# A change to a kernel

A Trainium2 kernel in raw Bass. Each change is traced through the code before it is run; then its result is given, and at the end why.

## The inputs

From the reference program:

~~~python
kernel_name = 'mk_seq_preln_d2_jaxref_r8_1d0784'
~~~

The reference program's inputs, by name, type and shape:

~~~text
L0_attn_x: float32 [2, 1024, 128]
L0_attn_Wq: float32 [128, 128]
L0_attn_Wk: float32 [128, 128]
L0_attn_Wv: float32 [128, 128]
L0_attn_Wo: float32 [128, 128]
L0_attn_W_gamma: float32 [16]
L0_attn_b_gamma: float32 [16]
L0_attn_W_lambda: float32 [16]
L0_attn_b_lambda: float32 [16]
L0_ffn_router_w: float32 [16, 128]
L0_ffn_bias: float32 [16]
L0_ffn_gate_w: float32 [16, 128, 128]
L0_ffn_up_w: float32 [16, 128, 128]
L0_ffn_down_w: float32 [16, 128, 128]
L0_ffn_sh_gate_w: float32 [128, 256]
L0_ffn_sh_up_w: float32 [128, 256]
L0_ffn_sh_down_w: float32 [256, 128]
L1_attn_A: float32 [128, 128]
L1_attn_B: float32 [128, 128]
L1_attn_C: float32 [128, 128]
L1_attn_gamma: float32 [128]
L1_attn_beta: float32 [128]
L1_ffn_q_w: float32 [128, 128]
L1_ffn_q_b: float32 [128]
L1_ffn_k_w: float32 [128, 64]
L1_ffn_k_b: float32 [64]
L1_ffn_v_w: float32 [128, 64]
L1_ffn_v_b: float32 [64]
L1_ffn_o_w: float32 [128, 128]
L1_ffn_o_b: float32 [128]
L1_ffn_router_w: float32 [128, 8]
L1_ffn_router_b: float32 [8]
L1_ffn_w1: float32 [8, 128, 256]
L1_ffn_b1: float32 [8, 256]
L1_ffn_w2: float32 [8, 256, 128]
L1_ffn_b2: float32 [8, 128]
~~~

## The kernel

This version passes the check below. Parts that the changes do not touch are left out, as marked.

~~~python
from contextlib import ExitStack
import concourse.bass as bass
from concourse import mybir
F32 = mybir.dt.float32
I32 = mybir.dt.int32
F16 = mybir.dt.float16
BF16 = mybir.dt.bfloat16
ALU = mybir.AluOpType
ACT = mybir.ActivationFunctionType
AX = mybir.AxisListType.X
B, T, D = 2, 1024, 128
P = 128
NT = B * T // P
TB = T // P
CH = 512
NC = B * T // CH
H1, DK = 16, 8
E0, NG, TKG, K0, NSH = 16, 4, 2, 4, 2
WR = 4
SEG = 256
SEGS = T // SEG
H3, KPH = 16, 4
LAT = H3 * KPH
E1, TOPK = 8, 2
HG = 4
NHG = H3 // HG
# ... lines 27 to 32 stand in the diff
    def __call__(self, ins):
        self.n += 1
        ins.then_inc(self.sem, 1)
        self.eng.wait_ge(self.sem, self.base + self.n)
        return ins
def rsqrt(nc, link, y, x, t):
    link(nc.vector.tensor_scalar(y.bitcast(I32), x.bitcast(I32), 1, None, ALU.logical_shift_right))
    link(nc.vector.tensor_scalar(y.bitcast(I32), y.bitcast(I32), -1.0, RSQRT_SEED, ALU.mult, ALU.add))
    for _ in range(3):
        link(nc.vector.tensor_tensor(t, y, y, ALU.mult))
        link(nc.vector.scalar_tensor_tensor(out=t, in0=x, scalar=-0.5, in1=t, op0=ALU.mult, op1=ALU.mult))
        link(nc.vector.scalar_tensor_tensor(out=y, in0=t, scalar=1.5, in1=y, op0=ALU.add, op1=ALU.mult))
def ln_moments(nc, link, stats, small):
    mean, rstd, dif, cv = (small[:, k, :] for k in range(4))
    nc.vector.tensor_tensor(dif, stats[:, :, 1], stats[:, :, 4], ALU.subtract)
    nc.vector.tensor_tensor(mean, stats[:, :, 1], stats[:, :, 4], ALU.add)
    link(nc.vector.tensor_tensor(cv, stats[:, :, 2], stats[:, :, 5], ALU.add))
    nc.vector.tensor_scalar(mean, mean, 0.5, None, ALU.mult)
    nc.vector.tensor_scalar(cv, cv, 1.0 / D, LN_EPS, ALU.mult, ALU.add)
    link(nc.vector.tensor_tensor(dif, dif, dif, ALU.mult))
    link(nc.vector.scalar_tensor_tensor(out=cv, in0=dif, scalar=0.25, in1=cv, op0=ALU.mult, op1=ALU.add))
    rsqrt(nc, link, rstd, cv, dif)
def layer_norm(nc, link, dst, src, stats, small, done, n=NT):
    for i in range(n):
        ins = nc.vector.bn_stats(stats[:, i, :], src[:, i, :])
    link(ins)
    ln_moments(nc, link, stats, small)
    for i in range(n):
        nc.vector.tensor_scalar(dst[:, i, :], src[:, i, :], small[:, 0, i:i + 1], small[:, 1, i:i + 1],
                                ALU.subtract, ALU.mult).then_inc(done, 1)
def seg_tiles(c):
    n = SEG // P
    return [b * TB + c * n + q for b in range(B) for q in range(n)]
def build(nc, a, out, stage):
    ctx = ExitStack()
    with ctx:
        def sb(name, shape, dt=F32):
            return ctx.enter_context(nc.sbuf_tensor(name, shape, dt))
        def sem(name):
            return ctx.enter_context(nc.semaphore(name))
        banks = ctx.enter_context(nc.psum_tensor("banks", [P, 8, 512], F32))
        ps = [banks[:, i, :] for i in range(8)]
        m = {
            "x": sb("x", [P, NT, D]), "xn": sb("xn", [P, NT, D]), "xT": sb("xT", [P, B * T]),
            "stats": sb("stats", [P, NT, 6]), "small": sb("small", [P, 4, NT]),
            "ident": sb("ident", [P, P]), "banks": banks,
        }
        g = {"ld_x": [sem(f"ld_x{i}") for i in range(NC)], "ld_id": sem("ld_id")}
        with ExitStack() as own:
            gated_recurrence(nc, own, a, m, g, ps)
        with ExitStack() as both:
            m["wt"] = both.enter_context(nc.sbuf_tensor("wt", [P, WR, 3, D], F32))
            m["comb"] = both.enter_context(nc.sbuf_tensor("comb", [P, NT, E0], F32))
            if stage >= 2:
                with ExitStack() as own:
                    grouped_experts(nc, own, a, m, g, ps)
            if stage >= 3:
                with ExitStack() as own:
                    gelu_recurrence(nc, own, a, m, g, ps)
        if stage >= 4:
            with ExitStack() as own:
                attention_experts(nc, own, a, m, g, ps)
        stored = sem("stored")
        with nc.Block() as block:
            @block.sync
            def _(sp):
                o = out.rearrange("b (i p) d -> p (b i) d", p=P)
                for c in range(NC):
                    sp.dma_start(o[:, 4 * c:4 * c + 4, :], m["x"][:, 4 * c:4 * c + 4, :]).then_inc(stored, 16)
                sp.wait_ge(stored, 16 * NC)
def scoped(nc, own):
    def sb(name, shape, dt=F32):
        return own.enter_context(nc.sbuf_tensor(name, shape, dt))
    def sem(name):
        return own.enter_context(nc.semaphore(name))
    return sb, sem
def gated_recurrence(nc, own, a, m, g, ps):
    sb, sem = scoped(nc, own)
    x, xn, xT, stats, small, ident = (m[k] for k in ("x", "xn", "xT", "stats", "small", "ident"))
    wT = sb("wT", [P, 3, D])
    wk_rep = sb("wk_rep", [P, DK, P])
    wo_rep = sb("wo_rep", [P, DK, D])
    par = sb("par", [P, 4, H1])
    qT = sb("qT", [P, B * T])
# ... lines 117 to 127 left out
    ld_w, ld_p, ld_o = sem("a_ld_w"), sem("a_ld_p"), sem("a_ld_o")
# ... lines 129 to 137 left out
    with nc.Block() as block:
        @block.sync
        def _(sp):
            xin = a["x"].rearrange("b (i p) d -> p (b i) d", p=P)
            for c in range(NC):
                sp.dma_start(x[:, 4 * c:4 * c + 4, :], xin[:, 4 * c:4 * c + 4, :]).then_inc(g["ld_x"][c], 16)
            for k, name in enumerate(("W_gamma", "b_gamma", "W_lambda", "b_lambda")):
                src = a[name].rearrange("(o h) -> o h", o=1)
                sp.dma_start(par[:, k, :], src.broadcast_to([P, H1])).then_inc(ld_p, 16)
        @block.scalar
        def _(act):
            act.dma_start(ident[:], a["ident"]).then_inc(g["ld_id"], 16)
            for k, name in enumerate(("WkT", "WqT", "WvT")):
                act.dma_start(wT[:, (1, 0, 2)[k], :], a[name]).then_inc(ld_w, 16)
# ... lines 152 to 154 left out
            for c in range(NC):
                act.wait_ge(xT_ps, 4 * c + 4)
                nc.scalar.copy(xT[:, CH * c:CH * c + CH], ps[c][:]).then_inc(xT_done, 1)
# ... lines 158 to 161 left out
            for c in range(NC):
                for k, dst in enumerate((qT, vT)):
                    act.wait_ge(proj, 2 * c + k + 1)
                    nc.scalar.copy(dst[:, CH * c:CH * c + CH], ps[4 + (2 * c + k) % 4][:]).then_inc(proj_out, 1)
# ... lines 166 to 169 left out
            nc.scalar.copy(rho_x[:].rearrange("p i (h v) -> p (i h) v", v=DK), spread(gat[:, 2])).then_inc(rho_spread, 1)
            for c in range(NC):
                act.wait_ge(exp_ps, 2 * c + 1)
                nc.scalar.copy(rhoE[:, CH * c:CH * c + CH], ps[2 * (c % 2)][:]).then_inc(rho_out, 1)
        @block.gpsimd
        def _(pool):
            pool.wait_ge(ld_w, 48)
            for j in range(DK):
                src = wT[:, 1, j::DK].rearrange("p (h o) -> p h o", o=1).broadcast_to([P, H1, DK])
                nc.gpsimd.tensor_copy(wk_rep[:, j, :].rearrange("p (h v) -> p h v", v=DK), src).then_inc(rep, 1)
# ... lines 180 to 190 left out
        def _(pe):
            pe.wait_ge(g["ld_id"], 16)
            for i in range(NT):
                pe.wait_ge(xn_done, i + 1)
                nc.tensor.transpose(ps[i // 4][:, P * (i % 4):P * (i % 4) + P], xn[:, i, :], ident[:]).then_inc(xT_ps, 1)
            pe.wait_ge(ld_w, 48)
# ... lines 197 to 208 left out
            for c in range(NC):
# ... lines 210 to 215 left out
                for k in range(2):
                    for i in range(4):
                        mm = nc.tensor.transpose(ps[2 * (c % 2) + k][:, P * i:P * i + P],
                                                 (rho_x, g_x)[k][:, 4 * c + i, :], ident[:])
                    mm.then_inc(exp_ps, 1)
# ... lines 221 to 225 left out
            def key_column(n):
                if n >= 2:
                    pe.wait_ge(w_done, n - 1)
                for h in range(2):
                    c = T * (n // DK) + CH * h
                    mm = nc.tensor.matmul(ps[2 * (n % 2) + h][:], wk_rep[:, n % DK, :], xT[:, c:c + CH],
                                          start=True, stop=True)
                mm.then_inc(k_ps, 1)
            key_column(0)
            for n in range(B * DK):
# ... lines 236 to 239 left out
                for i in range(TB):
                    mm = nc.tensor.matmul(ps[4 + 2 * b + i // 4][:, P * (i % 4):P * (i % 4) + P],
                                          qS[:, n % 2, P * i:P * i + P], wo_rep[:, j, :],
                                          start=(j == 0 and i % 4 == 0), stop=(j == DK - 1), skip_group_check=True)
                mm.then_inc(o_ps, 1)
        @block.vector
        def _(ve):
# ... lines 247 to 250 left out
            for c in range(NC):
# ... lines 252 to 254 left out
                nc.vector.tensor_reduce(s2[:, 4 * c:4 * c + 4, :],
                                        ksq[:, 4 * c:4 * c + 4, :].rearrange("p i (h j) -> p i h j", j=DK),
                                        AX, ALU.add).then_inc(s_done, 1)
# ... lines 258 to 266 left out
            for k in range(2):
                link(nc.vector.tensor_tensor(gat[:, k], s1[:], bc(2 * k), ALU.mult))
                ins = nc.vector.tensor_tensor(gat[:, k], gat[:, k], bc(2 * k + 1), ALU.add)
                if k == 0:
                    link(ins)
            ins.then_inc(z_done, 1)
# ... lines 273 to 286 left out
            for n in range(B * DK):
                b = n // DK
                ve.wait_ge(k_ps, n + 1)
                for h in range(2):
                    ins = nc.vector.tensor_tensor(w[:, n % 2, CH * h:CH * h + CH],
                                                  uT[:, T * b + CH * h:T * b + CH * h + CH],
                                                  ps[2 * (n % 2) + h][:], ALU.mult)
                ins.then_inc(w_done, 1)
# ... lines 295 to 297 left out
                nc.vector.tensor_tensor_scan(S[:, n % 2, :], rhoE[:, T * b:T * b + T], w[:, n % 2, :], 0.0,
                                             ALU.mult, ALU.add).then_inc(S_done, 1)
            for b in range(B):
                ve.wait_ge(o_ps, DK * (b + 1))
                for h in range(2):
                    i = TB * b + 4 * h
                    xs = x[:, i:i + 4, :].rearrange("p i d -> p (i d)")
                    nc.vector.tensor_tensor(xs, xs, ps[4 + 2 * b + h][:], ALU.add)
def turn_tiles(nc, eng, ps, src, ident, ready, turned, first=0):
    for i in range(first, first + NT):
        eng.wait_ge(ready, i + 1)
        nc.tensor.transpose(ps[i // 4][:, P * (i % 4):P * (i % 4) + P], src[:, i, :], ident[:]).then_inc(turned, 1)
def grouped_experts(nc, own, a, m, g, ps):
    sb, sem = scoped(nc, own)
    x, xn, xT, stats, small, ident = (m[k] for k in ("x", "xn", "xT", "stats", "small", "ident"))
    wt, comb = m["wt"], m["comb"]
    wsh = sb("b_wsh", [P, NSH, 3, D])
    rw = sb("b_rw", [P, E0])
# ... lines 316 to 323 left out
    tot = sb("b_tot", [P, NT])
    th = sb("b_th", [P, 2, CH])
    act_ = sb("b_act", [P, 2, CH])
    ld_c, ld_s, ld_w = sem("b_ld_c"), sem("b_ld_s"), [sem(f"b_ld_w{j}") for j in range(WR)]
    dve, xn_done, xT_ps, xT_done = sem("b_dve"), sem("b_xn"), sem("b_xT_ps"), sem("b_xT")
    logit, esig = sem("b_logit"), sem("b_esig")
    h_ps, u_ps, th_done, hu_done, y_ps, acc_done = (sem("b_" + n) for n in ("h", "u", "th", "hu", "y", "acc"))
    gtmp = sem("b_gtmp")
    SHARED = NSH * NC
    first = xT[:].rearrange("p (b t) -> p b t", b=B)[:, :, 0:SEG]
    with nc.Block() as block:
        @block.sync
        def _(sp):
            sp.dma_start(rw[:], a["router0"]).then_inc(ld_c, 16)
            sp.dma_start(bias[:], a["bias0"].rearrange("(o e) -> o e", o=1).broadcast_to([P, E0])).then_inc(ld_c, 16)
            sp.dma_start(low_e[:].rearrange("p i j -> p (i j)"),
                         a["low_e"].rearrange("(o e) -> o e", o=1).broadcast_to([P, E0 * E0])).then_inc(ld_c, 16)
            sp.dma_start(low_g[:].rearrange("p i j -> p (i j)"),
                         a["low_g"].rearrange("(o e) -> o e", o=1).broadcast_to([P, NG * NG])).then_inc(ld_c, 16)
            for k in range(NSH):
                sp.dma_start(wsh[:, k].rearrange("p m c -> p (m c)"), a["moe0"][E0 + k]).then_inc(ld_s, 16)
            w = a["moe0"][0:E0].rearrange("(f k) r c -> k f r c", k=WR)
            for j in range(WR):
                sp.dma_start(wt[:, j].rearrange("p m c -> p (m c)"), w[j, 0]).then_inc(ld_w[j], 16)
            with nc.sync.Fori(1, E0 // WR) as f:
                for j in range(WR):
                    sp.wait_ge(y_ps, f * WR + (SHARED - WR + j + 1))
                    sp.dma_start(wt[:, j].rearrange("p m c -> p (m c)"),
                                 w[j, bass.ds(f, 1)].rearrange("o r c -> r (o c)")).then_inc(ld_w[j], 16)
        @block.scalar
        def _(act):
            for c in range(NC):
                act.wait_ge(xT_ps, 4 * c + 4)
                nc.scalar.copy(xT[:, CH * c:CH * c + CH], ps[c][:]).then_inc(xT_done, 1)
# ... lines 358 to 361 left out
            def half_tanh(n, k):
                act.wait_ge(h_ps, n + 1)
# ... lines 364 to 369 left out
        def _(pe):
            turn_tiles(nc, pe, ps, xn, ident, xn_done, xT_ps)
            pe.wait_ge(ld_c, 64)
            pe.wait_ge(xT_done, NC)
            for i in range(NT):
                mm = nc.tensor.matmul(ps[4][:, E0 * i:E0 * i + E0], xT[:, P * i:P * i + P], rw[:], start=True, stop=True)
            mm.then_inc(logit, 1)
            pe.wait_ge(esig, 1)
            def up(n, k, w, cols):
                pe.wait_ge(hu_done, n + 1)
                nc.tensor.matmul(ps[k][:], w[:, 0, :], cols, start=True, stop=True).then_inc(h_ps, 1)
                nc.tensor.matmul(ps[2 + k][:], w[:, 1, :], cols, start=True, stop=True).then_inc(u_ps, 1)
            def down(n, k, w):
                pe.wait_ge(hu_done, n + 3)
                pe.wait_ge(acc_done, n + 1)
                for i in range(4):
                    mm = nc.tensor.matmul(ps[4 + k][:, P * i:P * i + P], act_[:, k, P * i:P * i + P],
                                          w[:, 2, :], start=True, stop=True)
                mm.then_inc(y_ps, 1)
# ... lines 389 to 394 left out
            pe.wait_ge(ld_w[0], 16)
            up(SHARED, 0, wt[:, 0], first)
            down(SHARED - 1, 1, wsh[:, NSH - 1])
            with nc.tensor.Fori(0, E0 // WR - 1) as f:
                for j in range(WR):
                    nxt = (j + 1) % WR
                    pe.wait_ge(ld_w[nxt], f * 16 + (16 if j + 1 < WR else 32))
                    up(f * WR + (SHARED + j + 1), (j + 1) % 2, wt[:, nxt], first)
                    down(f * WR + (SHARED + j), j % 2, wt[:, j])
            for j in range(WR):
                n = SHARED + E0 - WR + j
                if j + 1 < WR:
                    pe.wait_ge(ld_w[j + 1], 16 * (E0 // WR))
# ... lines 408 to 410 left out
        def _(ve):
            link = Chain(ve, dve)
            nc.vector.memset(tot[:], 0.0).then_inc(hu_done, 2)
            nc.vector.memset(rk[:], 0.0).then_inc(acc_done, 2)
# ... lines 415 to 446 left out
            def silu(n, k):
                ve.wait_ge(th_done, n + 1)
                nc.vector.scalar_tensor_tensor(out=act_[:, k, :], in0=th[:, k, :], scalar=1.0, in1=ps[k][:],
                                               op0=ALU.add, op1=ALU.mult).then_inc(gtmp, 1)
# ... lines 451 to 453 left out
            def accumulate(n, k, tiles, weight):
                ve.wait_ge(y_ps, n + 1)
                ve.wait_ge(acc_done, n + 2)
                for q, i in enumerate(tiles):
                    ins = nc.vector.scalar_tensor_tensor(out=x[:, i, :], in0=ps[4 + k][:, P * q:P * q + P],
                                                         scalar=weight(i), in1=x[:, i, :], op0=ALU.mult, op1=ALU.add)
                ins.then_inc(acc_done, 1)
            def shared(n):
                accumulate(n, n % 2, range(4 * (n % NC), 4 * (n % NC) + 4), lambda i: 0.5)
            def expert(n, k, e):
                accumulate(n, k, seg_tiles(0), lambda i: comb[:, i, bass.ds(e, 1)])
# ... lines 465 to 477 left out
def ranks(nc, link, out, val, scratch, low, n):
# ... lines 479 to 481 left out
    own = val.rearrange("p t (i o) -> p t i o", o=1).broadcast_to([P, NT, n, n])
# ... lines 483 to 488 left out
def gelu_recurrence(nc, own, a, m, g, ps):
    sb, sem = scoped(nc, own)
    x, xn, xT, stats, small, ident = (m[k] for k in ("x", "xn", "xT", "stats", "small", "ident"))
    wt, comb = m["wt"], m["comb"]
# ... lines 493 to 496 left out
    GATE, TANH, UP, GATED, HIDDEN, DOWN, ADD = 0, 2, 4, 3, 7, 10, 12
# ... lines 498 to 513 left out
    ld_a, ld_w = sem("c_lda"), [sem(f"c_ld_w{j}") for j in range(WR)]
# ... lines 515 to 519 left out
    y_ps, nrm = sem("c_y"), sem("c_nrm")
# ... lines 521 to 527 left out
    with nc.Block() as block:
        @block.sync
        def _(sp):
            for k, name in enumerate(("AT", "BT", "CT")):
                sp.dma_start(wABC[:, k, :], a[name]).then_inc(ld_a, 16)
            for k, name in enumerate(("gamma", "beta")):
                sp.dma_start(gb[:, k, :], a[name].rearrange("(o e) -> o e", o=1).broadcast_to([P, D])).then_inc(ld_a, 16)
            w = a["moe0"][0:E0].rearrange("(f k) r c -> k f r c", k=WR)
            with nc.sync.Fori(0, SEGS - 1) as c:
                with nc.sync.Fori(0, E0 // WR) as f:
                    for j in range(WR):
                        sp.wait_ge(down_ps, c * (4 * E0) + f * (4 * WR) + 4 * (j + 1))
                        sp.dma_start(wt[:, j].rearrange("p m c -> p (m c)"),
                                     w[j, bass.ds(f, 1)].rearrange("o r c -> r (o c)")).then_inc(ld_w[j], 16)
        @block.scalar
        def _(act):
            nc.scalar.preload_act_table(ACT.Gelu)
            def chunk(c, beside):
                act.wait_ge(nxT_ps, c + 1)
                nc.scalar.copy(nxT[:].rearrange("p b t -> p (b t)"), ps[0][:]).then_inc(nxT_done, 1)
# ... lines 548 to 584 left out
        def _(pe):
# ... lines 586 to 591 left out
            def beside_step(s, c, r, tiles):
                j, w = s // SLOT, s % SLOT
                before = tiles + 4 * j
                if GATE <= w < GATE + 4 or UP <= w < UP + 4:
                    up = w >= UP
                    i = w % 4
                    if w == GATE:
                        pe.wait_ge(ld_w[j], c * (16 * (E0 // WR)) + r * 16 + 16)
# ... lines 600 to 602 left out
                    nc.tensor.matmul(ps[2 * up + i // 2][:, P * (i % 2):P * (i % 2) + P], wt[:, j, int(up), :],
                                     xT[:, bass.ds(t, P)], start=True, stop=True).then_inc(up_ps if up else gate_ps, 1)
# ... lines 605 to 609 left out
            def chunk(c, beside):
                for i in range(4):
                    pe.wait_ge(nx_done, c * 4 + (i + 1))
                    mm = nc.tensor.transpose(ps[0][:, P * i:P * i + P], nx[:, i, :], ident[:])
                mm.then_inc(nxT_ps, 1)
# ... lines 615 to 634 left out
            pe.wait_ge(kept, T // HALF + 2)
            for i in range(NT):
                hp = hall[:].rearrange("p b t -> p (b t)")[:, P * i:P * i + P]
                nc.tensor.matmul(ps[i // 4][:, P * (i % 4):P * (i % 4) + P], hp, wABC[:, 2, :],
                                 start=True, stop=True).then_inc(y_ps, 1)
        @block.vector
        def _(ve):
# ... lines 642 to 647 left out
            def norm(n, link, tiles):
                for i in range(4):
                    ins = nc.vector.bn_stats(stats4[:, i, :], tiles[i])
                link(ins)
# ... lines 652 to 664 left out
            def beside_step(s, c, r, tiles):
                j, w = s // SLOT, s % SLOT
                before = tiles + 4 * j
                if GATED <= w < GATED + 4:
                    i = w - GATED
                    ve.wait_ge(th_done, before + (2 * (i // 2) + 2))
                    nc.vector.scalar_tensor_tensor(out=hid[:, i, :], in0=th[:, i, :], scalar=1.0,
                                                   in1=ps[i // 2][:, P * (i % 2):P * (i % 2) + P],
                                                   op0=ALU.add, op1=ALU.mult).then_inc(gated, 1)
                elif HIDDEN <= w < HIDDEN + 4:
# ... lines 675 to 679 left out
                elif ADD <= w < ADD + 4:
# ... lines 681 to 684 left out
                    nc.vector.scalar_tensor_tensor(out=xc[:, i, :], in0=ps[i // 2][:, P * (i % 2):P * (i % 2) + P],
                                                   scalar=cc[:, i, bass.ds(r * WR + j, 1)], in1=xc[:, i, :],
                                                   op0=ALU.mult, op1=ALU.add).then_inc(added, 1)
            def chunk(c, beside):
                with nc.vector.Fori(0, ROUNDS) as r:
                    steps = c * SEG + r * RING
                    tiles = c * (4 * E0) + r * (4 * WR)
                    for s in range(RING):
                        ve.wait_ge(hf_done, steps + (s + 1))
                        nc.vector.tensor_tensor(h2[:, s, :], hf[:, s, :], h1[:, s, :], ALU.subtract).then_inc(h2_done, 1)
                        if beside:
                            beside_step(s, c, r, tiles)
                if beside:
# ... lines 698 to 701 left out
            ve.wait_ge(xc_in, 3 * (SEGS - 1))
            for i in range(NT):
                ve.wait_ge(y_ps, i + 1 if i % 4 else i + 4)
                ins = nc.vector.bn_stats(stats[:, i, :], ps[i // 4][:, P * (i % 4):P * (i % 4) + P])
            link(ins)
            ln_moments(nc, link, stats, small)
            for i in range(NT):
                ins = nc.vector.tensor_scalar(xn[:, i, :], ps[i // 4][:, P * (i % 4):P * (i % 4) + P],
                                              small[:, 0, i:i + 1], small[:, 1, i:i + 1], ALU.subtract, ALU.mult)
            link(ins)
            whole = lambda k: gb[:, k, :].rearrange("p (o e) -> p o e", o=1).broadcast_to([P, NT, D])
            link(nc.vector.tensor_tensor(xn[:], xn[:], whole(0), ALU.mult))
            link(nc.vector.tensor_tensor(xn[:], xn[:], whole(1), ALU.add))
# ... lines 715 to 724 stand in the diff
GROUPS = B * NHG
UNITS = HG * TB
AHEAD = 8
PIECES = 4
PIECE = T // PIECES
NM = 1 + 2 * PARTS
TURN_AT = 6
MAX_AT = UNITS - 2
READ = 2 * PIECES
def selections():
    import numpy as np
    sel = np.zeros((2, H3, KPH, NHG, 2, PARTS, HG, 32), np.float32)
    for h in range(H3):
        for t, parts in enumerate(TERMS):
            for side in range(2):
# ... lines 740 to 749 stand in the diff
    col = sb("d_col", [P, 3 + HG])
    vb = sb("d_vb", [P, LAT])
    sel = sb("d_sel", [P, NHG, 2, PARTS, P], BF16)
    idb = sb("d_idb", [P, P], BF16)
    qk = sb("d_qk", [P, B * T])
    part = sb("d_part", [P, PARTS, B * T], BF16)
    vall = sb("d_vall", [P, GROUPS, TB, HG, KPH])
    vs = sb("d_vs", [P, 2, TB, HG, 32])
    rows = sb("d_rows", [P, 2, GROUPS, T], BF16)
    km = sb("d_km", [P, 2, HG, T], BF16)
    qh = sb("d_qh", [P, 2, HG, T], BF16)
    qm = sb("d_qm", [P, 2, T], BF16)
    mx = sb("d_mx", [P, 2, TB, HG])
# ... lines 763 to 765 left out
    ex = sb("d_ex", [P, NE, T])
    ot = sb("d_ot", [P, T])
    rs = sb("d_rs", [P, TB, HG])
    ao = sb("d_ao", [P, NT, LAT])
    aoT = xT[0:LAT]
    ld_c, dve, xn_done, xT_ps, xT_done = (sem("d_" + n) for n in ("ldc", "dve", "xn", "xT_ps", "xT"))
    qk_ps, qk_done, split, v_ps, v_done, hs_in = (sem("d_" + n) for n in ("qk_ps", "qk", "split", "v_ps", "v", "hs"))
    r_ps, r_out, km_done, qh_done, vs_done = (sem("d_" + n) for n in ("r_ps", "r_out", "km", "qh", "vs"))
    s_ps, s_max, qm_ps, qm_out = (sem("d_" + n) for n in ("s_ps", "smax", "qm_ps", "qm_out"))
    e_ps, e_done, pv, ot_done, ot_ps, ao_done = (sem("d_" + n) for n in ("e_ps", "e", "pv", "ot", "ot_ps", "ao"))
    aoT_ps, aoT_done, mla_ps, fin = (sem("d_" + n) for n in ("aoT_ps", "aoT", "mla_ps", "fin"))
    ready, mdve, rs_done = sem("d_ready"), sem("d_mdve"), sem("d_rs")
    aov = ao[:].rearrange("p (b s) (g c) -> p b g s c", b=B, g=NHG)
# ... lines 779 to 785 stand in the diff
        with engine.Fori(1, GROUPS // 2 - 1) as f:
            for k in range(2):
                body(f * 2 + k, k, True, 2)
        body(GROUPS - 2, 0, True, 1)
        body(GROUPS - 1, 1, True, 0)
    with nc.Block() as block:
        @block.sync
        def _(sp):
            sp.dma_start(wqk[:], a["wqk"]).then_inc(ld_c, 16)
            sp.dma_start(wv[:], a["wv1"]).then_inc(ld_c, 16)
            sp.dma_start(wo[:], a["wo1"]).then_inc(ld_c, 16)
            sp.dma_start(col[:, 0:1], a["bqk"].rearrange("(p o) -> p o", o=1)).then_inc(ld_c, 16)
            sp.dma_start(col[:, 1:2], a["ob1"].rearrange("(p o) -> p o", o=1)).then_inc(ld_c, 16)
            sp.dma_start(col[:, 2:3 + HG], a["rows"]).then_inc(ld_c, 16)
# ... lines 800 to 805 stand in the diff
            for c in range(NC):
                act.wait_ge(xT_ps, 4 * c + 4)
                nc.scalar.copy(xT[:, CH * c:CH * c + CH], ps[c][:]).then_inc(xT_done, 1)
            act.wait_ge(ld_c, LOADS)
            for c in range(NC):
                act.wait_ge(qk_ps, c + 1)
                nc.scalar.activation(qk[:, CH * c:CH * c + CH], ps[4 + c][:], ACT.Identity, bias=col[:, 0:1]).then_inc(qk_done, 1)
            nc.scalar.preload_act_table(ACT.Exp)
            for i, (n, side, h) in enumerate(SPREADS):
                act.wait_ge(r_ps, i + 1)
                dst = rows[:, side, n, CH * h:CH * h + CH]
                if side:
                    nc.scalar.activation(dst, bank_of(i)[:], ACT.Identity, bias=col[:, 2:3]).then_inc(r_out, 1)
                else:
                    nc.scalar.copy(dst, bank_of(i)[:]).then_inc(r_out, 1)
            def q_rows(n, k, h):
                act.wait_ge(qm_ps, n * 2 + (h + 1))
                nc.scalar.copy(qm[:, k, CH * h:CH * h + CH], ps[h][:]).then_inc(qm_out, 1)
            def take_outputs(n, h):
                act.wait_ge(pv, n * (TB * PIECES) + (READ + (TB - 1) * PIECES + 2 * (h + 1)))
                nc.scalar.copy(ot[:, CH * h:CH * h + CH], ps[6 + h][:]).then_inc(ot_done, 1)
            def group(n, k, before, after):
                for u in range(UNITS):
                    if after and u >= MAX_AT:
# ... lines 830 to 833 left out
                    nc.scalar.activation(ex[:, u % NE, :], banks[:, 2 + 2 * (u % 2):4 + 2 * (u % 2), :].rearrange("p k c -> p (k c)"),
                                         ACT.Exp, scale=0.5).then_inc(e_done, 1)
                    if before and u in (2, 3):
                        if before is not FIRST:
# ... lines 838 to 844 left out
            for c in range(NC):
                act.wait_ge(aoT_ps, 4 * c + 4)
                nc.scalar.copy(aoT[:, CH * c:CH * c + CH], ps[c][0:LAT, :]).then_inc(aoT_done, 1)
            for c in range(NC):
                act.wait_ge(mla_ps, c + 1)
                nc.scalar.activation(mla[:, CH * c:CH * c + CH], ps[4 + c][:], ACT.Identity, bias=col[:, 1:2]).then_inc(fin, 1)
        @block.gpsimd
        def _(pool):
# ... lines 853 to 855 left out
            nc.gpsimd.tensor_tensor(x[:], x[:], xn[:], ALU.add).then_inc(hs_in, 1)
            def one_head_rows(dst, side, n, done):
                for hh in range(HG):
                    src = rows[:, side, bass.ds(n, 1), :].rearrange("p o t -> p (o t)")
                    nc.gpsimd.tensor_tensor(dst[:, hh, :], src, col[:, 3 + hh:4 + hh].broadcast_to([P, T]), ALU.mult).then_inc(done, 1)
            def values_of(n, k):
                src = vall[:, bass.ds(n, 1)].rearrange("p o s h k -> p (o s) h k")
                nc.gpsimd.tensor_copy(vs[:, k, :, :, 0:KPH], src).then_inc(vs_done, 1)
            pool.wait_ge(ld_c, LOADS)
# ... lines 865 to 868 left out
            pool.wait_ge(v_done, B)
# ... lines 870 to 880 left out
            with nc.gpsimd.Fori(0, GROUPS // 2 - 1) as f:
# ... lines 882 to 885 left out
        def _(pe):
            turn_tiles(nc, pe, ps, xn, ident, xn_done, xT_ps)
            pe.wait_ge(ld_c, LOADS)
            for c in range(NC):
                pe.wait_ge(xT_done, c + 1)
                nc.tensor.matmul(ps[4 + c][:], wqk[:], xT[:, CH * c:CH * c + CH], start=True, stop=True).then_inc(qk_ps, 1)
# ... lines 892 to 895 left out
            def spread(i):
# ... lines 897 to 900 left out
                for k in range(PARTS):
                    if i < 4:
                        pe.wait_ge(split, PARTS * (c // CH) + k + 1)
                    mm = nc.tensor.matmul(bank_of(i)[:], sel[:, n % NHG, side, k, :], part[:, k, c:c + CH],
                                          start=(k == 0), stop=(k == PARTS - 1))
                mm.then_inc(r_ps, 1)
# ... lines 907 to 922 left out
            def q_and_max(n, h, seen):
# ... lines 924 to 927 left out
                for i in range(4):
                    mm = nc.tensor.matmul(ps[h][:, P * i:P * i + P], mrow[:, 4 * h + i].rearrange("p h c -> p (h c)"), idb[:],
                                          start=False, stop=True, skip_group_check=True)
                mm.then_inc(qm_ps, 1)
            def weights(n, k, u, before):
# ... lines 933 to 935 left out
                for h in range(2):
                    mm = nc.tensor.matmul(ps[2 + 2 * (u % 2) + h][:], km[:, k, hh, P * tt:P * tt + P],
                                          qm[:, k, CH * h:CH * h + CH], start=True, stop=True)
                mm.then_inc(e_ps, 1)
            def values(n, k, v):
# ... lines 941 to 944 left out
                for hh in range(HG):
                    mm = nc.tensor.matmul(ps[6 + c // CH][32 * hh:32 * hh + 32, c % CH:c % CH + PIECE], vs[:, k, tt, hh, :],
# ... lines 947 to 949 left out
                mm.then_inc(pv, 1)
# ... lines 951 to 960 left out
            def turn_outputs(n, h, seen):
                pe.wait_ge(ot_done, n * 2 + (h + 1))
                pe.wait_ge(s_max, seen)
                for i in range(TB // 2):
                    mm = nc.tensor.transpose(ps[h][:, P * i:P * i + P], ot[:, CH * h + P * i:CH * h + P * i + P], ident[:])
                mm.then_inc(ot_ps, 1)
            def group(n, k, before, after):
                for u in range(UNITS):
# ... lines 969 to 978 left out
                    at = u - (TURN_AT if turns else MAX_AT)
# ... lines 980 to 993 left out
                    if turns:
                        pe.wait_ge(ao_done, n * 2 + (at - 1))
                    else:
                        pe.wait_ge(qm_out, n * 2 + (3 + at))
# ... lines 998 to 1001 left out
            pe.wait_ge(v_done, B)
# ... lines 1003 to 1023 left out
            for i in range(NT):
                nc.tensor.transpose(ps[i // 4][0:LAT, P * (i % 4):P * (i % 4) + P], ao[:, i, :], ident[:]).then_inc(aoT_ps, 1)
            for c in range(NC):
                pe.wait_ge(aoT_done, c + 1)
                nc.tensor.matmul(ps[4 + c][:], wo[:], aoT[:, CH * c:CH * c + CH], start=True, stop=True).then_inc(mla_ps, 1)
        @block.vector
        def _(ve):
# ... lines 1031 to 1033 left out
            for c in range(NC):
                ve.wait_ge(qk_done, c + 1)
                at = slice(CH * c, CH * c + CH)
                for k in range(PARTS):
                    nc.vector.tensor_copy(part[:, k, at], qk[:, at]).then_inc(split, 1)
                    if k < PARTS - 1:
                        ve.wait_ge(split, PARTS * c + k + 1)
                        link(nc.vector.tensor_tensor(qk[:, at], qk[:, at], part[:, k, at], ALU.subtract))
                if c == 0:
                    ve.wait_ge(ld_c, LOADS)
                    for b in range(B):
                        ve.wait_ge(v_ps, NT)
                        nc.vector.tensor_tensor(vall[:, NHG * b:NHG * b + NHG].rearrange("p g s h k -> p s g (h k)"),
                                                ps[b][:].rearrange("p (s g e) -> p s g e", s=TB, g=NHG),
                                                vb[:].rearrange("p (o g e) -> p o g e", o=1, g=NHG).broadcast_to([P, TB, NHG, HG * KPH]),
                                                ALU.add).then_inc(v_done, 1)
# ... lines 1050 to 1057 left out
            def maximum_beside(n, u, after, h, place):
                if u + AHEAD < UNITS:
                    if after >= 1:
                        maximum(n + 1, u + AHEAD, h, place)
                elif after >= 2:
                    maximum(n + 2, u + AHEAD - UNITS, h, place)
            def maxima_to_rows(n, step):
                part_of = lambda p: mrow[:, :, :, MAX_ROW + p]
                if step == 0:
                    ve.wait_ge(s_max, n * (2 * UNITS) + 2 * UNITS)
                    ins = nc.vector.tensor_tensor(mtop[:], mx[:, 0], mx[:, 1], ALU.max)
                else:
                    ve.wait_ge(mdve, n * NM + step)
                    if step == 1:
                        ins = nc.vector.tensor_scalar(mtop[:], mtop[:], -1.0, None, ALU.mult)
                    elif step % 2 == 0:
                        ins = nc.vector.tensor_copy(part_of(step // 2 - 1), mtop[:])
                    else:
                        ins = nc.vector.tensor_tensor(mtop[:], mtop[:], part_of(step // 2 - 1), ALU.subtract)
                ins.then_inc(mdve, 1)
                if step == 0:
                    ve.wait_ge(mdve, n * NM + 1)
            def outputs(n, h):
# ... lines 1081 to 1085 left out
                dst = aov[:, bass.ds(n // NHG, 1), bass.ds(n % NHG, 1), 4 * h:4 * h + 4, :]
                nc.vector.tensor_tensor(dst.rearrange("p a c s (q k) -> p (a c s) q k", q=HG), o[:, :, :, 0:KPH],
                                        r.rearrange("p s (q o) -> p s q o", o=1).broadcast_to([P, 4, HG, KPH]),
                                        ALU.mult).then_inc(ao_done, 1)
            def group(n, k, before, after):
                for u in range(UNITS):
                    if after and 0 <= u + AHEAD - UNITS < NM:
                        maxima_to_rows(n + 1, u + AHEAD - UNITS)
                    swapped = (before and u == TURN_AT) or (after and u == MAX_AT)
                    for place, h in enumerate((1, 0) if swapped else (0, 1)):
                        if before and place == 1 and TURN_AT <= u < TURN_AT + 2:
                            outputs(n - 1, u - TURN_AT)
                        maximum_beside(n, u, after, h, place)
            ve.wait_ge(ready, 1)
            for u in range(UNITS):
                for h in range(2):
                    maximum(0, u, h, h)
            for step in range(NM):
                maxima_to_rows(0, step)
            for u in range(AHEAD):
                for h in range(2):
                    maximum(1, u, h, h)
# ... lines 1108 to 1145 stand in the diff
                    sp.dma_start(wt[:, k].rearrange("p m c -> p (m c)"),
                                 w[k, bass.ds(f, 1)].rearrange("o r c -> r (o c)")).then_inc(ld_w[k], 16)
        @block.scalar
        def _(act):
# ... lines 1150 to 1220 stand in the diff
            link(nc.vector.tensor_tensor(pr[:], ps[6][:, 0:NT * E1].rearrange("p (i e) -> p i e", e=E1),
                                         rb[:].rearrange("p (o e) -> p o e", o=1).broadcast_to([P, NT, E1]), ALU.add))
            link(nc.vector.tensor_reduce(tot[:], pr[:], AX, ALU.max))
            nc.vector.tensor_tensor(pr[:], pr[:], wide(tot[:], E1), ALU.subtract).then_inc(arg, 1)
            ve.wait_ge(ex_done, 1)
            link(nc.vector.tensor_reduce(tot[:], pr[:], AX, ALU.add))
            link(nc.vector.reciprocal(tot[:], tot[:]))
            link(nc.vector.tensor_tensor(pr[:], pr[:], wide(tot[:], E1), ALU.mult))
            ranks(nc, link, rk[:], pr[:], rank, low, E1)
            link(nc.vector.tensor_scalar(flat(rk[:]), flat(rk[:]), float(TOPK), None, ALU.is_lt))
            link(nc.vector.tensor_tensor(pr[:], pr[:], rk[:], ALU.mult))
            link(nc.vector.tensor_reduce(tot[:], pr[:], AX, ALU.add))
            link(nc.vector.tensor_scalar(tot[:], tot[:], 1e-8, None, ALU.add))
# ... lines 1234 to 1253 stand in the diff
    import concourse.bacc as bacc
    from concourse import mybir as mb
    from concourse.bass_utils import run_bass_kernel_spmd
    i = {k: np.asarray(v) for k, v in inputs.items()}
    arrays = {
        "x": i["L0_attn_x"],
        "WqT": i["L0_attn_Wq"].T, "WkT": i["L0_attn_Wk"].T, "WvT": i["L0_attn_Wv"].T, "WoT": i["L0_attn_Wo"].T,
        "W_gamma": i["L0_attn_W_gamma"], "b_gamma": i["L0_attn_b_gamma"],
        "W_lambda": i["L0_attn_W_lambda"], "b_lambda": i["L0_attn_b_lambda"],
        "ident": np.eye(128, dtype=np.float32),
        "AT": i["L1_attn_A"].T, "BT": i["L1_attn_B"].T, "CT": i["L1_attn_C"].T,
        "gamma": i["L1_attn_gamma"], "beta": i["L1_attn_beta"],
        "wqk": np.concatenate([i["L1_ffn_q_w"].reshape(128, 16, 8)[:, :, :4].reshape(128, 64), i["L1_ffn_k_w"]], axis=1),
# ... lines 1267 to 1271 left out
        "moe1": np.concatenate([i["L1_ffn_w1"], i["L1_ffn_w2"].reshape(8, 2, 128, 128).transpose(0, 2, 1, 3).reshape(8, 128, 256)], axis=2),
        "b1T": i["L1_ffn_b1"].reshape(16, 128).T, "b2": i["L1_ffn_b2"],
        "router1": i["L1_ffn_router_w"], "rb1": i["L1_ffn_router_b"],
        "low_1": np.tri(8, k=-1, dtype=np.float32).reshape(-1),
        "router0": i["L0_ffn_router_w"].T, "bias0": i["L0_ffn_bias"],
# ... lines 1277 to 1290 left out
~~~

## The check

Each version is built for the chip and then run in the instruction-level simulator with its race detector on. The run must end, and the outputs must be finite and agree with the reference within bounds. A version can fail by a data race, a semaphore race, a deadlock, NaN or inf, wrong values, a read of memory that it has not written, or a refusal by the build. The simulator fills memory that was never written with NaN and refuses most reads of bytes that still belong to an earlier tile.

## Change 1, to the kernel above

~~~diff
--- before.py
+++ after.py
@@ -27,6 +27,7 @@
 LN_EPS = 1e-5
 ZSCALE = 64.0
 RSQRT_SEED = float(0x5F3759DF)
+FIRST = "first"
 class Chain:
     def __init__(self, eng, sem, base=0):
         self.eng, self.sem, self.base, self.n = eng, sem, base, 0
@@ -715,10 +716,19 @@
             link(nc.vector.tensor_tensor(x[:], x[:], xn[:], ALU.add))
 def attention_experts(nc, own, a, m, g, ps):
     sb, sem = scoped(nc, own)
-    mla = sb("d_mla", [P, B * T])
+    e = {
+        "mla": sb("d_mla", [P, B * T]),
+        "wt": sb("e_wt", [P, 2, 4, D]),
+        "b1": sb("e_b1", [P, 2 * E1]),
+        "b2": sb("e_b2", [E1, D]),
+        "rw": sb("e_rw", [P, E1]),
+        "rb": sb("e_rb", [P, E1]),
+        "low": sb("e_low", [P, E1, E1]),
+        "ld_c": sem("e_ld_c"), "ld_w": [sem("e_ld_w0"), sem("e_ld_w1")],
+    }
     with ExitStack() as inner:
-        attention(nc, inner, a, m, g, ps, mla)
-    gelu_experts(nc, own, a, m, g, ps, mla)
+        attention(nc, inner, a, m, g, ps, e)
+    gelu_experts(nc, own, a, m, g, ps, e)
 PARTS = 3
 TERMS = ((0, 0), (0, 1), (1, 0), (1, 1), (0, 2), (2, 0))
 MAX_ROW = len(TERMS) * KPH
@@ -740,10 +750,10 @@
                 for k in range(KPH):
                     sel[side, h, k, h // HG, side, parts[side], h % HG, t * KPH + k] = 1
     return sel.reshape(P, NHG * 2 * PARTS * P)
-def attention(nc, own, a, m, g, ps, mla):
+def attention(nc, own, a, m, g, ps, e):
     sb, sem = scoped(nc, own)
     x, xn, xT, stats, small, ident = (m[k] for k in ("x", "xn", "xT", "stats", "small", "ident"))
-    banks = m["banks"]
+    banks, mla = m["banks"], e["mla"]
     wqk = sb("d_wqk", [P, P])
     wv = sb("d_wv", [P, LAT])
     wo = sb("d_wo", [LAT, D])
@@ -779,7 +789,6 @@
     SPREADS = [(n, side, h) for n in range(GROUPS) for side in (1, 0) for h in range(2)]
     def bank_of(i):
         return ps[2 + i % 6]
-    FIRST = "first"
     def groups(engine, body):
         body(0, 0, False, 2)
         body(1, 1, FIRST, 2)
@@ -800,6 +809,14 @@
             sp.dma_start(vb[:], a["vb1"].rearrange("(o e) -> o e", o=1).broadcast_to([P, LAT])).then_inc(ld_c, 16)
             sp.dma_start(sel[:].rearrange("p g s k c -> p (g s k c)"), a["sel"]).then_inc(ld_c, 16)
             sp.dma_start(idb[:], a["identb"]).then_inc(ld_c, 16)
+            w = a["moe1"].rearrange("(f k) r c -> k f r c", k=2)
+            for k in range(2):
+                sp.dma_start(e["wt"][:, k].rearrange("p m c -> p (m c)"), w[k, 0]).then_inc(e["ld_w"][k], 16)
+            for dst, src in ((e["rw"][:], a["router1"]), (e["b1"][:], a["b1T"]), (e["b2"][:], a["b2"]),
+                             (e["rb"][:], a["rb1"].rearrange("(o e) -> o e", o=1).broadcast_to([P, E1])),
+                             (e["low"][:].rearrange("p i j -> p (i j)"),
+                              a["low_1"].rearrange("(o e) -> o e", o=1).broadcast_to([P, E1 * E1]))):
+                sp.dma_start(dst, src).then_inc(e["ld_c"], 16)
         LOADS = 16 * 9
         @block.scalar
         def _(act):
@@ -1108,38 +1125,26 @@
             groups(nc.vector, group)
             for h in range(2):
                 outputs(GROUPS - 1, h)
-def gelu_experts(nc, own, a, m, g, ps, mla):
+def gelu_experts(nc, own, a, m, g, ps, e):
     sb, sem = scoped(nc, own)
     x, ident = m["x"], m["ident"]
-    wt = sb("e_wt", [P, 2, 4, D])
-    b1 = sb("e_b1", [P, 2 * E1])
+    mla, wt, b1, b2, rw, rb, low = (e[k] for k in ("mla", "wt", "b1", "b2", "rw", "rb", "low"))
+    ld_c, ld_w = e["ld_c"], e["ld_w"]
     b1e = sb("e_b1e", [P, 2, 2])
-    b2 = sb("e_b2", [E1, D])
-    rw = sb("e_rw", [P, E1])
-    rb = sb("e_rb", [P, E1])
-    low = sb("e_low", [P, E1, E1])
     rank = sb("e_rank", [P, 2, NT, E1 * E1])
     rk = sb("e_rk", [P, NT, E1])
     pr = sb("e_pr", [P, NT, E1])
     tot = sb("e_tot", [P, NT])
     combT = sb("e_combT", [E1, B * T])
     act_ = sb("e_act", [P, 2, 2, CH])
-    ld_c, ld_w = sem("e_ld_c"), [sem("e_ld_w0"), sem("e_ld_w1")]
     b_cur = sem("e_b_cur")
     dve, logit, arg, ex_done, comb_done = (sem("e_" + n) for n in ("dve", "logit", "arg", "ex", "comb"))
-    cT_ps, cT_done, b_ps, h_ps, act_done, y_ps, acc_done = (sem("e_" + n) for n in
-                                                           ("cT_ps", "cT", "b_ps", "h", "act", "y", "acc"))
+    cT_ps, cT_done, b_ps, b_in, h_ps, act_done, y_ps, acc_done = (
+        sem("e_" + n) for n in ("cT_ps", "cT", "b_ps", "b_in", "h", "act", "y", "acc"))
     with nc.Block() as block:
         @block.sync
         def _(sp):
             w = a["moe1"].rearrange("(f k) r c -> k f r c", k=2)
-            for k in range(2):
-                sp.dma_start(wt[:, k].rearrange("p m c -> p (m c)"), w[k, 0]).then_inc(ld_w[k], 16)
-            for dst, src in ((rw[:], a["router1"]), (b1[:], a["b1T"]), (b2[:], a["b2"]),
-                             (rb[:], a["rb1"].rearrange("(o e) -> o e", o=1).broadcast_to([P, E1])),
-                             (low[:].rearrange("p i j -> p (i j)"),
-                              a["low_1"].rearrange("(o e) -> o e", o=1).broadcast_to([P, E1 * E1]))):
-                sp.dma_start(dst, src).then_inc(ld_c, 16)
             with nc.sync.Fori(1, E1 // 2) as f:
                 for k in range(2):
                     sp.wait_ge(y_ps, f * (2 * NC) + ((k - 1) * NC + 2))
@@ -1150,71 +1155,86 @@
             act.wait_ge(arg, 1)
             nc.scalar.activation(pr[:].rearrange("p i e -> p (i e)"), pr[:].rearrange("p i e -> p (i e)"),
                                  ACT.Exp).then_inc(ex_done, 1)
-            for c in range(NC):
-                act.wait_ge(cT_ps, 4 * c + 4)
-                nc.scalar.copy(combT[:, CH * c:CH * c + CH], ps[4 + c % 2][0:E1, :]).then_inc(cT_done, 1)
             nc.scalar.preload_act_table(ACT.Gelu)
-            with nc.scalar.Fori(0, E1 // 2) as f:
-              for k in range(2):
-                e = f * 2 + k
-                nc.scalar.copy(b1e[:, k], b1[:, bass.ds(e * 2, 2)]).then_inc(b_cur, 1)
-                act.wait_ge(b_cur, e + 1)
+            def expert(n, k, last=False):
+                nc.scalar.copy(b1e[:, k], b1[:, bass.ds(n * 2, 2)]).then_inc(b_cur, 1)
+                act.wait_ge(b_cur, n + 1)
                 for c in range(NC):
-                    act.wait_ge(y_ps, e * NC + (c + 1))
+                    act.wait_ge(y_ps, n * NC + (c + 1))
                     for h in range(2):
-                        act.wait_ge(h_ps, e * (2 * NC) + (2 * c + h + 1))
+                        act.wait_ge(h_ps, n * (2 * NC) + (2 * c + h + 1))
                         nc.scalar.activation(act_[:, c % 2, h, :], ps[2 * (c % 2) + h][:], ACT.Gelu,
                                              bias=b1e[:, k, h:h + 1]).then_inc(act_done, 1)
+                    if last:
+                        act.wait_ge(cT_ps, c + 1)
+                        nc.scalar.copy(combT[:, CH * c:CH * c + CH], ps[6 + c % 2][0:E1, :]).then_inc(cT_done, 1)
+            with nc.scalar.Fori(0, E1 // 2 - 1) as f:
+                for k in range(2):
+                    expert(f * 2 + k, k)
+            expert(E1 - 2, 0, last=True)
+            expert(E1 - 1, 1)
         @block.tensor
         def _(pe):
             pe.wait_ge(ld_c, 80)
             for i in range(NT):
                 mm = nc.tensor.matmul(ps[6][:, E1 * i:E1 * i + E1], mla[:, P * i:P * i + P], rw[:], start=True, stop=True)
             mm.then_inc(logit, 1)
-            pe.wait_ge(comb_done, 1)
-            for i in range(NT):
-                c = i // 4
-                if i % 4 == 0 and c >= 2:
-                    pe.wait_ge(cT_done, c - 1)
-                nc.tensor.transpose(ps[4 + c % 2][0:E1, P * (i % 4):P * (i % 4) + P], pr[:, i, :], ident[:]).then_inc(cT_ps, 1)
-            pe.wait_ge(cT_done, NC)
-            for i in range(NT):
-                c = i // 4
-                mm = nc.tensor.matmul(ps[c][:, P * (i % 4):P * (i % 4) + P], combT[:, P * i:P * i + P], b2[:],
-                                      start=True, stop=True)
-            mm.then_inc(b_ps, 1)
-            pe.wait_ge(acc_done, 2)
-            def up(k, e, c):
-                if k or c >= 2:
-                    pe.wait_ge(act_done, e * (2 * NC) + 2 * (c - 1))
+            def up(n, k, c):
+                if not (n is FIRST and c < 2):
+                    pe.wait_ge(act_done, (0 if n is FIRST else n) * (2 * NC) + 2 * (c - 1))
                 for h in range(2):
                     nc.tensor.matmul(ps[2 * (c % 2) + h][:], wt[:, k, h, :], mla[:, CH * c:CH * c + CH],
                                      start=True, stop=True).then_inc(h_ps, 1)
-            def down(k, e, c):
-                pe.wait_ge(act_done, e * (2 * NC) + (2 * c + 2))
-                pe.wait_ge(acc_done, e * NC + (c + 1))
+            def down(n, k, c):
+                pe.wait_ge(act_done, n * (2 * NC) + (2 * c + 2))
+                pe.wait_ge(acc_done, n * NC + (c + 1))
                 for i in range(4):
                     for h in range(2):
                         mm = nc.tensor.matmul(ps[4 + c % 2][:, P * i:P * i + P], act_[:, c % 2, h, P * i:P * i + P],
                                               wt[:, k, 2 + h, :], start=(h == 0), stop=(h == 1))
                 mm.then_inc(y_ps, 1)
-            with nc.tensor.Fori(0, E1 // 2) as f:
-                for k in range(2):
-                    e = f * 2 + k
-                    pe.wait_ge(ld_w[k], f * 16 + 16)
-                    up(k, e, 0)
-                    up(k, e, 1)
-                    down(k, e, 0)
-                    up(k, e, 2)
-                    down(k, e, 1)
-                    up(k, e, 3)
-                    down(k, e, 2)
-                    down(k, e, 3)
+            def turn_weights(c):
+                if c >= 2:
+                    pe.wait_ge(cT_done, c - 1)
+                for i in range(4):
+                    mm = nc.tensor.transpose(ps[6 + c % 2][0:E1, P * i:P * i + P], pr[:, 4 * c + i, :], ident[:])
+                mm.then_inc(cT_ps, 1)
+            def b2_product(c):
+                pe.wait_ge(cT_done, min(c + 3, NC))
+                if c >= 2:
+                    pe.wait_ge(b_in, c - 1)
+                for i in range(4):
+                    at = CH * c + P * i
+                    mm = nc.tensor.matmul(ps[6 + c % 2][:, P * i:P * i + P], combT[:, at:at + P], b2[:], start=True, stop=True)
+                mm.then_inc(b_ps, 1)
+            def expert(n, k, after, beside=None):
+                down(n, k, 0)
+                for c in range(1, NC + 1):
+                    if c + 1 < NC:
+                        up(n, k, c + 1)
+                    elif after is not None:
+                        if c + 1 == NC:
+                            pe.wait_ge(ld_w[1 - k], after)
+                        up(n + 1, 1 - k, c + 1 - NC)
+                    if c < NC:
+                        down(n, k, c)
+                    if beside:
+                        beside(c - 1)
+            pe.wait_ge(ld_w[0], 16)
+            up(FIRST, 0, 0)
+            up(FIRST, 0, 1)
+            with nc.tensor.Fori(0, E1 // 2 - 1) as f:
+                expert(f * 2, 0, f * 16 + 16)
+                expert(f * 2 + 1, 1, f * 16 + 32)
+            pe.wait_ge(comb_done, 1)
+            expert(E1 - 2, 0, 16 * (E1 // 2), turn_weights)
+            expert(E1 - 1, 1, None, b2_product)
         @block.vector
         def _(ve):
             link = Chain(ve, dve)
             flat = lambda t: t.rearrange("p i e -> p (i e)")
             nc.vector.memset(rk[:], 0.0).then_inc(y_ps, 2)
+            nc.vector.memset(tot[:], 0.0).then_inc(acc_done, 2)
             wide = lambda t, n: t.rearrange("p (i o) -> p i o", o=1).broadcast_to([P, NT, n])
             ve.wait_ge(ld_c, 80)
             ve.wait_ge(logit, 1)
@@ -1234,20 +1254,23 @@
             link(nc.vector.reciprocal(tot[:], tot[:]))
             link(nc.vector.tensor_scalar(tot[:], tot[:], 0.3, None, ALU.mult))
             nc.vector.tensor_tensor(pr[:], pr[:], wide(tot[:], E1), ALU.mult).then_inc(comb_done, 1)
-            ve.wait_ge(b_ps, 1)
-            for c in range(NC):
-                xs = x[:, 4 * c:4 * c + 4, :].rearrange("p i d -> p (i d)")
-                ins = nc.vector.tensor_tensor(xs, xs, ps[c][:], ALU.add)
-            ins.then_inc(acc_done, 2)
-            ve.wait_ge(acc_done, 2)
-            with nc.vector.Fori(0, E1) as e:
+            ve.wait_ge(comb_done, 1)
+            def expert(n, last=False):
                 for c in range(NC):
-                    ve.wait_ge(y_ps, e * NC + (c + 3))
+                    ve.wait_ge(y_ps, n * NC + (c + 3))
                     for i in range(4 * c, 4 * c + 4):
                         ins = nc.vector.scalar_tensor_tensor(out=x[:, i, :], in0=ps[4 + c % 2][:, P * (i % 4):P * (i % 4) + P],
-                                                             scalar=pr[:, i, bass.ds(e, 1)], in1=x[:, i, :],
+                                                             scalar=pr[:, i, bass.ds(n, 1)], in1=x[:, i, :],
                                                              op0=ALU.mult, op1=ALU.add)
                     ins.then_inc(acc_done, 1)
+                    if last:
+                        ve.wait_ge(b_ps, c + 1)
+                        ve.wait_ge(acc_done, NC * E1 - NC + c + 3)
+                        xs = x[:, 4 * c:4 * c + 4, :].rearrange("p i d -> p (i d)")
+                        nc.vector.tensor_tensor(xs, xs, ps[6 + c % 2][:], ALU.add).then_inc(b_in, 1)
+            with nc.vector.Fori(0, E1 - 1) as n:
+                expert(n)
+            expert(E1 - 1, last=True)
 _STAGE = 4
 def kernel(**inputs):
     import numpy as np
~~~

### Trace

1. The hunks, in order.
- `FIRST` moves from a local of `attention` to module level.
- `attention_experts` allocates `mla`, `e_wt`, `b1`, `b2`, `rw`, `rb`, `low` and semaphores `ld_c`, `ld_w` before attention, in dict `e`.
- `attention` takes `mla` from `e`; its sync queue gains 2 weight loads and 5 constant loads.
- `gelu_experts` unpacks `e`, drops those loads and adds semaphore `b_in`.
- ACT: `combT` copies move from before the experts into expert E1-2, from banks 6/7; `cT_ps` is now counted once per chunk.
- PE: the expert loop is software-pipelined. The transposes of `pr` and the `b2` product run beside the last two experts in banks 6/7.
- DVE: `memset(tot)` seeds `acc_done` by 2. The `b2` add moves beside expert 7.

2. Who loads what the second block reads? The five constant loads give `ld_c` 5·16 = 80, matching `pe.wait_ge(ld_c, 80)` and `ve.wait_ge(ld_c, 80)`. ACT reads `b1` only after `act.wait_ge(arg, 1)`, and `arg` comes from DVE after its own `ld_c` wait. `wt[:, 0]` is read after `pe.wait_ge(ld_w[0], 16)`. These waits use the full multiples of 16 that the Trainium skill's page "DMA: Bandwidth & Descriptors" asks for. The tiles live in `own`, outside `inner`, so no attention tile shares their bytes.

3. Space: about 5 KiB more is live during attention. `ex` is sized by `NE`, whose value is in lines left out, so the total cannot be formed. No fault is shown.

4. Weight reloads. Sync waits on `y_ps` for `f*8 + ((k-1)*4+2)`: f=1, k=0 gives 6; k=1 gives 10. With the seed of 2, expert 0 ends at 2+4 = 6 and expert 1 at 10. All `up` calls of an expert precede its `down(…, 3)`, and the one `up(n+1, …, 0)` in between reads the other slot. On PE, f=0 waits `ld_w[1]` ≥ 16 and `ld_w[0]` ≥ 32; f=2 waits 48 and 64; expert 6 waits `ld_w[1]` ≥ 64. Four loads per slot give 64. These agree.

5. Bank reuse in the steady loop. `up(n, k, c)` waits `act_done` ≥ 8n+2(c-1): for n=0, c=2 it is 2, the gelu pair of chunk 0. For n=1, c=0 it is 6, chunk 2 of expert 0; for n=1, c=1 it is 8. `down` waits `acc_done` ≥ 4n+c+1; with the seed of 2, chunk (n, c-2) accumulated is exactly that value. ACT waits `y_ps` ≥ 4n+c+1, which frees `act_[:, c % 2]` after the `down` two chunks earlier. DVE waits 4n+c+3, the `down` of its own chunk. All four close.

6. Does the early start stall against routing? PE sends `logit` first; ACT does the `Exp` before any Gelu; of PE and ACT, DVE waits on `logit` and `ex_done` only. PE stops at `down(0, 0, 2)` for `acc_done` ≥ 3 until DVE has routed, and DVE needs nothing further from PE for that. Experts 0 to 5 run. DVE reads bank 6 meanwhile, and PE writes banks 0 to 5.

7. Expert 6, where the transposes are interleaved. Is each `cT_ps` wait on ACT met by a transpose PE can reach? State at entry: experts 0 to 5 give `act_done` = 48, and `up(6,0)`, `up(6,1)` have been issued by expert 5's steps c=3 and c=4.

ACT, `expert(E1 - 2, 0, last=True)`, c=0: `act.wait_ge(y_ps, 25)`, then `h_ps` 49 and 50, two Gelus, `act_done` = 50. Next, inside the same `for c` body, `if last: act.wait_ge(cT_ps, c + 1)`, that is `cT_ps` ≥ 1. Only then does c=1 begin.

PE, `expert(E1 - 2, 0, 64, turn_weights)`:
- `down(6, 0, 0)`: waits `act_done` ≥ 50, met.
- c=1: `up(6, 0, 2)` waits 48+2 = 50, met.
- c=1: `down(6, 0, 1)` waits `act_done` ≥ 48+2·1+2 = 52.
- c=1: only after that, `beside(c - 1)` = `turn_weights(0)`, whose `mm.then_inc(cT_ps, 1)` gives the first count.

`act_done` 52 needs the Gelus of chunk 1, which stand on the ACT queue behind the wait for `cT_ps` ≥ 1. `cT_ps` 1 needs the transpose standing on the PE queue behind the wait for `act_done` ≥ 52.

8. Can another increment break the cycle? `cT_ps` is incremented only in `turn_weights`; it has no seed like those of `y_ps` and `acc_done`. `act_done` is incremented only by ACT's Gelus. The TensorE page of the Trainium skill lets PE pull LDWEIGHTS ahead but keeps matmuls in program order, so the transpose cannot pass the waiting `down`. ACT is strict FIFO, and its wait blocks what follows. The indentation is checked: `if last:` sits at the level of `for h in range(2)`, and `if beside:` follows `if c < NC:`. The cycle holds on every schedule.

9. Expert 7's side, briefly. `b2_product(0)` waits `cT_done` ≥ 3, and c=1 waits 4. DVE's `b2` add waits `b_ps` ≥ 1 after accumulating (7,0). PE reaches `b2_product(0)` after `down(7,1)`, which needs `acc_done` ≥ 30 = 2+28, met before (7,0) is accumulated. `down(7,2)` needs 31, which (7,0) gives before the `b_ps` wait. No second cycle appears there. The add's `acc_done` wait of 28+c+3 is the value after accumulating chunk c, so it orders `x`.

10. Weighing. Counts, banks and reloads of the steady loop close. The certain fault is the circular wait in expert 6: ACT at `cT_ps` ≥ 1, PE at `act_done` ≥ 52. DVE then stalls at the `y_ps` of (6,1). No earlier race was found in the printed lines. The forecast is a hang.

Verdict before the run: it deadlocks (chance of passing: 3 in 100).

### Result

The version deadlocked.

~~~text
DeadlockException: Deadlock detected!
simulate(): machine quiescent with 6 timeline(s) still parked — deadlock:
  Core 0: PE waits for ACT, ACT waits for PE.
  The program has branches, so an instruction said to be still to come may never run.
  Core 0: PE is stuck at I-10327 (EventSemaphore, just before kernel.py:1193): e_act (Sem223) is 50 and must be >= 52. ACT I-10076 (Activation, kernel.py:1166) would add 1, but comes 2 instructions after I-10073, where ACT is stuck; 13 more instructions would add to it.
  Core 0: ACT is stuck at I-10073 (TensorCopy, kernel.py:1170): e_cT_ps (Sem218) is 0 and must be >= 1. PE I-10339 (Matmult, kernel.py:1200) would add 1, but comes 12 instructions after I-10327, where PE is stuck; 3 more instructions would add to it.
  Core 0: PL is stuck at I-10667 (EventSemaphore): barrier_Pool_Activation_PE_DVE_SP_gather (Sem96) is 1 and must be >= 4. SP I-10684 (Drain, just after kernel.py:102) would add 1, but comes 7 instructions after I-10665, where SP is stuck; 6 more instructions would add to it.
  Core 0: DVE is stuck at I-10837 (FusedRegOps, just before kernel.py:1262): e_y (Sem224) is 27 and must be >= 28. PE I-10335 (Matmult, kernel.py:1193) would add 1, but comes 8 instructions after I-10327, where PE is stuck; 6 more instructions would add to it.
  Core 0: SP is stuck at I-10665 (EventSemaphore, just before kernel.py:102): barrier_Pool_Activation_PE_DVE_SP_release (Sem97) is 0 and must be >= 1. PL I-10668 (EventSemaphore) would add 4, but comes 1 instruction after I-10667, where PL is stuck; 1 more instruction would add to it.
~~~

## Trying a fix

Step 7 found this fault. ACT's stop, `e_cT_ps` 0 against 1, is its `cT_ps` wait; PE's stop, `e_act` 50 against 52, is `down(6, 0, 1)`. DVE's `e_y` 27 against 28 follows. The repair puts each `beside` ahead of the `down` that needs the next Gelus.

~~~diff
--- before.py
+++ after.py
@@ -1217,8 +1217,8 @@
                             pe.wait_ge(ld_w[1 - k], after)
                         up(n + 1, 1 - k, c + 1 - NC)
+                    if beside:
+                        beside(c - 1)
                     if c < NC:
                         down(n, k, c)
-                    if beside:
-                        beside(c - 1)
             pe.wait_ge(ld_w[0], 16)
             up(FIRST, 0, 0)
~~~

In expert 6, `turn_weights(0)` now follows `up(6, 0, 2)`, which needs only `act_done` 50; the later transposes likewise need only Gelus already issued. In expert 7, `b2_product(2)` needs `b_in` 1, which needs `down(7, 1, 0)` and `b_ps` 1, both earlier on PE. Counts and banks stay unchanged. The remaining risk is a race or a wrong value in the last two experts, which the hang kept from running. Chance of passing: 90 in 100.

The patched version passed the check.

The pass confirms that expert 6 no longer hangs and that no race or wrong value shows in the last two experts; the patched version was not run on a chip. The later transposes need more than Gelus: `turn_weights(2)` stands behind the wait for `ld_w[1]` ≥ 64, and `turn_weights(2)` and `turn_weights(3)` wait for `cT_done` 1 and 2, whose `combT` copies need the transposes of chunks 0 and 1, earlier on PE. Moving `beside` cures the cycle. It gives up issuing `down(n, k, c)` ahead of the side work, in expert 7 too, where `b2_product` had no cycle; that part was not tested alone. ACT's `cT_ps` wait was another place to mend.

## Why change 1 failed

The deciding rule is that a wait holds everything behind it on its queue. It comes from the message; the Trainium skill adds strict FIFO on ScalarE and matmuls in program order. Before the change, transposes and `combT` copies ran ahead of all experts, so neither queue had an expert's `down` or Gelu between them. By those rules a chip would hang too (not run).

The trace in hindsight. The forecast was right, and steps 7 and 8 decided it. Step 10's stall of DVE at chunk 1 of expert 6 matches `e_y` 27 against 28, since the seed 2 plus 25 `down` groups make 27. The result settles the doubt in step 8 about another increment. The patched version issues `b2_product(c - 1)` before `down(7, 1, c)`, and its pass shows only that this order has no second cycle. The run settles, for this check, the space total that step 3 left open because `NE` stands in left-out lines.

To carry over. When side work is interleaved into two engines' pipelined loops, write both queues in order for every interleaved trip, starting with the first. Check that the consumer's wait does not stand ahead of instructions that the producer must see finished before it issues that side work.
